# A change to a kernel

A Trainium2 kernel in raw Bass. Each change is traced through the code before it is run; then its result is given, and at the end why.

## The inputs

The reference program's inputs, by name, type and shape:

~~~text
x: float32 [3750, 256]
src: int32 [123750]
dst: int32 [123750]
edge_type_8: int32 [123750]
L0_gnn_conv_weights: float32 [8, 4, 256, 64]
L0_gnn_attn_l: float32 [8, 4, 64]
L0_gnn_attn_r: float32 [8, 4, 64]
L0_gnn_h_bias: float32 [256]
L0_ffn_gate_w: float32 [256, 8]
L0_ffn_gate_b: float32 [8]
L0_ffn_W1: float32 [8, 256, 512]
L0_ffn_b1: float32 [8, 512]
L0_ffn_W2: float32 [8, 512, 256]
L0_ffn_b2: float32 [8, 256]
~~~

## The kernel

This version passes the check below. Parts that the changes do not touch are left out, as marked.

~~~python
from contextlib import ExitStack
import concourse.bass as bass
from concourse import mybir
ALU = mybir.AluOpType
ACT = mybir.ActivationFunctionType
F32 = mybir.dt.float32
I32 = mybir.dt.int32
U32 = mybir.dt.uint32
AX_X = mybir.AxisListType.X
P = 128
SLOTS = 8
STATIC = 4
CHUNK = 64
RING = 6
BIN = 63
SEARCH = 198
MASKED = -1.0e30
EPS = 1e-5
SLOPE = 0.2
class Steps:
    def __init__(self, eng, sem, base=0):
        self.eng, self.sem, self.base, self.n = eng, sem, base, 0
    def did(self, ins):
        ins.then_inc(self.sem, 1)
        self.n += 1
    def wait(self, back=0):
        if self.n - back > 0 or not isinstance(self.base, int):
            self.eng.wait_ge(self.sem, self.base + (self.n - back))
def bc(ap, axis, n):
    ap = ap.unsqueeze(axis)
    shape = list(ap.shape)
    shape[axis] = n
    return ap.to_broadcast(shape)
# ... lines 34 to 38 left out
    for _ in range(3):
# ... lines 40 to 47 left out
def shift_steps(nc, st, out, block, diff, half, bits, width):
    src, bufs = block, (half, block, out)
    for i, by in enumerate((4, 2, 1)):
        n = width + by - 1
        dst = bufs[i][:, :, 0:n]
        st.did(nc.vector.tensor_tensor(diff[:, :, 0:n], src[:, :, by:by + n], src[:, :, 0:n], ALU.subtract))
        st.wait()
        st.did(nc.vector.tensor_tensor(diff[:, :, 0:n], diff[:, :, 0:n], bc(bits[i], 2, n), ALU.mult))
        st.wait()
        st.did(nc.vector.tensor_tensor(dst, diff[:, :, 0:n], src[:, :, 0:n], ALU.add))
        st.wait()
        src = bufs[i]
def build(nc, x, src, dst, etype, conv, attn_l, attn_r, h_bias, gate_w, gate_b, W1, b1, W2, b2, out):
    N, D = x.shape
    E = src.shape[0]
    R, H, _, HD = conv.shape
    NE, _, HID = W1.shape
    KD, KH = D // P, HID // P
    HC = HD + 1
    AGG = H * HC
    ROW = AGG + H
    TN = 125
    T = N // TN
    J = N // TN
    EJ = E // TN
    W = -(-N // P)
    LAST = N - (W - 1) * P
    NF = E // SEARCH
    BW = CHUNK + SLOTS
    NB = E // SLOTS + 2
    NB += -NB % 16
    GN = NB * SLOTS + BW
    NBINS = BIN + 1
    assert TN * T == N and TN * EJ == E and EJ % SEARCH == 0 and D == H * HD and R * H == 32
    table = nc.dram_tensor("table", (N * R, ROW), F32).ap()
    node_tab = nc.dram_tensor("node_tab", (N, D + R * H), F32).ap()
    first_d = nc.dram_tensor("first_d", (NF,), F32).ap()
    edge_row = nc.dram_tensor("edge_row", (GN,), F32)
# ... lines 86 to 92 stand in the diff
    with ctx:
        def sb(name, shape, dt=F32, stack=ctx):
            return stack.enter_context(nc.sbuf_tensor(name, shape, dt))
        ident = sb("ident", [P, P])
# ... lines 97 to 103 stand in the diff
def phase1(nc, sb, sem, env):
    (x, src, dst, etype, conv, attn_l, attn_r, h_bias, table, node_tab, first_d, edge_row, blocks, start_d,
     ranked, nb_d, ident, idx_all, typ_all, rank_sb, nb_row, slot_id) = (env[k] for k in (
# ... lines 107 to 109 left out
    N, D, E, R, H, HD, KD, HC, AGG, ROW, TN, T, J, EJ, W, NF, BW, NB, GN, NBINS = (env[k] for k in (
        "N", "D", "E", "R", "H", "HD", "KD", "HC", "AGG", "ROW", "TN", "T", "J", "EJ", "W", "NF", "BW", "NB", "GN",
        "NBINS"))
    RH = R * H
    FEAT = R * D
    BANK = 512
# ... lines 116 to 121 left out
    with ctx:
        def t(name, shape, dt=F32):
            return sb(name, shape, dt, ctx)
# ... lines 125 to 159 left out
        hot = scratch[0:TN, 0:NBINS * J].rearrange("p (b j) -> p b j", b=NBINS)
        run = t("run", [TN, NBINS, J])
# ... lines 162 to 173 left out
        dchunk = wide[0:TN, 0:J * SEARCH].bitcast(I32).rearrange("p (j e) -> p j e", j=J)
        blk, half, diff = (wide[:, i * W * BW:(i + 1) * W * BW].rearrange("p (w k) -> p w k", w=W) for i in range(3))
        zero_f = t("zero_f", [1, GN - E])
# ... lines 177 to 183 stand in the diff
        off_ps = ctx.enter_context(nc.psum_tensor("off_ps", [P, BANK], F32))
        x_in = [sem(f"x_in{g}") for g in range(T // GT)]
# ... lines 186 to 195 left out
        blk_ok, blk_in, nb_ok, nb_out, nb_in = (sem(n) for n in ("blk_ok", "blk_in", "nb_ok", "nb_out", "nb_in"))
# ... lines 197 to 205 left out
        def _(sp):
# ... lines 207 to 223 left out
            sp.dma_start(flat_rows[0:E].rearrange("(p e) -> p e", **flat), erow[:]).then_inc(erow_out, 16)
            sp.dma_start(flat_rows[E:GN].rearrange("(p e) -> p e", p=1), zero_f[:]).then_inc(erow_out, 16)
            sp.wait_ge(erow_out, 32)
            sp.dma_start(blocks, bass.AP(edge_row, 0, [[SLOTS, NB], [1, BW]])).then_inc(blocks_out, 16)
# ... lines 228 to 232 left out
            sp.dma_start(ranked[N:W * P, :], zeros[0:PAD, :]).then_inc(zero_out, 16)
            sp.wait_ge(zero_out, 16)
            sp.wait_ge(ranked_out, 16 * J)
# ... lines 236 to 244 stand in the diff
                sp.wait_ge(xb_ok, g + 1)
                sp.dma_start(node_tab.rearrange("(t p) d -> p t d", p=TN)[:, g * GT:(g + 1) * GT, 0:D],
# ... lines 247 to 253 left out
        def _(pool):
# ... lines 255 to 257 left out
            g.memset(edges_end[:], float(E)).then_inc(pool_const, 1)
            g.memset(ident[:], 0.0).then_inc(ident0, 1)
# ... lines 260 to 267 left out
            g.iota(slot_i[:], pattern=[[1, CHUNK]], base=0, channel_multiplier=0).then_inc(pool_const, 1)
            pool.wait_ge(chunk_ok, 1)
            for j in range(J):
                g.indirect_dma_start(dchunk[:, j, :], None, dst.rearrange("(c e) -> c e", e=SEARCH),
                                     bass.IndirectOffsetOnAxis(chunk_u[:, j:j + 1], 0)).then_inc(chunk_in[j // 10], 16)
# ... lines 273 to 279 left out
            for w in range(W):
                g.indirect_dma_start(blk[:, w, :], None, blocks,
                                     bass.IndirectOffsetOnAxis(blk_u[:, w:w + 1], 0)).then_inc(blk_in, 16)
            pool.wait_ge(blk_in, 16 * W)
        @block.vector
        def _(dve):
            v = nc.vector
            st = Steps(dve, dstep)
            def go(ins):
                st.did(ins)
                st.wait()
            go(v.memset(ones[:], 1.0))
            for i in range(2):
                for h in range(H):
                    v.memset(stage[i][:, :, h * HC + HD:h * HC + HD + 1], 1.0).then_inc(ones_ok, 1)
# ... lines 295 to 297 left out
            v.scalar_tensor_tensor(out=erow[:], in0=src_sb[:], scalar=float(R), in1=typ_sb[:], op0=ALU.mult,
                                   op1=ALU.add).then_inc(erow_ok, 1)
# ... lines 300 to 320 left out
            dve.sem_inc(wa_ok, 1)
# ... lines 322 to 340 left out
            v.scalar_tensor_tensor(out=start[:], in0=cnt[:], scalar=float(SEARCH), in1=inner[:], op0=ALU.mult,
                                   op1=ALU.add).then_inc(start_ok, 1)
# ... lines 343 to 351 left out
            v.tensor_tensor(bin_cnt[:], run[:, :, J - 1], bin_st[:], ALU.subtract).then_inc(bins_ok, 1)
# ... lines 353 to 364 left out
            def residual(g):
                dve.wait_ge(xn_ok, (g + 1) * GT)
                s = slice(g * GT, (g + 1) * GT)
                v.tensor_tensor(x_all[:, s, :], x_all[:, s, :], bc(hb[:], 1, GT), ALU.add).then_inc(xb_ok, 1)
            residual(0)
            residual(1)
# ... lines 371 to 378 stand in the diff
            go(v.tensor_copy(deg_r[:], rank_sb[:, :, 2]))
            dve.wait_ge(blk_in, 16 * W)
            shift_steps(nc, st, typ_all[:], blk, diff, half, [bit_f[:, i, :] for i in range(3)], CHUNK)
# ... lines 382 to 390 left out
        def _(act):
# ... lines 392 to 396 left out
            def normalize(i, par):
                act.wait_ge(norm_ok, i // GT + 1)
                a.activation(xn[par][:], x_all[:, bass.ds(i, 1), :].rearrange("p o d -> p (o d)"), ACT.Identity,
                             bias=nmr[:, bass.ds(i, 1)], scale=rstd[:, bass.ds(i, 1)]).then_inc(xn_ok, 1)
# ... lines 401 to 405 left out
            def evacuate(i, par, pair, ahead):
# ... lines 407 to 410 left out
                for b in range(FB):
# ... lines 412 to 414 left out
                    a.copy(stage[par][:, b * RB:(b + 1) * RB, 0:AGG].rearrange("p r (h c) -> p r h c", h=H)[:, :, :, 0:HD],
                           feat_ps[b][0:TN, :].rearrange("p (r h d) -> p r h d", r=RB, h=H)).then_inc(feat_free[b], 1)
# ... lines 417 to 429 left out
            act.wait_ge(ones_ok, 2 * H)
# ... lines 431 to 438 left out
        def _(pe):
            m = nc.tensor
            def transposes(i, par):
# ... lines 442 to 444 left out
                for k in range(KD):
                    last = m.transpose(tr_ps[par][:, k * TN:(k + 1) * TN], xn[par][:, k * P:(k + 1) * P],
                                       ident[0:TN, 0:TN])
                last.then_inc(tr_ok, 1)
            def products(i, par, ahead=True):
                pe.wait_ge(xnT_ok, i + 1)
                for b in range(FB):
# ... lines 452 to 455 left out
                    for k in range(KD):
                        last = m.matmul(feat_ps[b][0:TN, :], xnT[par][:, k, :], wc[:, k, b * BANK:(b + 1) * BANK],
                                        start=(k == 0), stop=(k == KD - 1))
                    last.then_inc(feat_ok, 1)
# ... lines 460 to 462 left out
                for k in range(KD):
                    last = m.matmul(score_ps[0:TN, 0:2 * RH], xnT[par][:, k, :], wa[:, k, :], start=(k == 0),
                                    stop=(k == KD - 1))
                last.then_inc(score_ok, 1)
# ... lines 467 to 483 left out
def phase2(nc, sb, sem, env):
    (W1, b1, W2, b2, gate_w, gate_b, out, table, node_tab, blocks, ident, idx_all, typ_all, rank_sb, nb_row,
     slot_id) = (env[k] for k in (
         "W1", "b1", "W2", "b2", "gate_w", "gate_b", "out", "table", "node_tab", "blocks", "ident", "idx_all",
         "typ_all", "rank_sb", "nb_row", "slot_id"))
    N, D, E, R, H, HD, HC, AGG, ROW, W, LAST, BW, NE, HID, KD, KH = (env[k] for k in (
        "N", "D", "E", "R", "H", "HD", "HC", "AGG", "ROW", "W", "LAST", "BW", "NE", "HID", "KD", "KH"))
# ... lines 491 to 502 stand in the diff
    b2s = sb("b2s", [NE, D])
    gw = sb("gw", [P, KD, NE])
    gb = sb("gb", [P, NE])
    idx_st = [sb(f"idx_st{i}", [P, CHUNK + 1], U32) for i in range(2)]
    node_row = [sb(f"node_row{i}", [P, D + RH]) for i in range(2)]
    xo = [sb(f"xo{i}", [P, D]) for i in range(2)]
# ... lines 509 to 524 stand in the diff
    hn = sb("hn", [P, D])
# ... lines 526 to 532 left out
    hT = [sb(f"hT{i}", [P, KH, P]) for i in range(2)]
# ... lines 534 to 549 left out
    xbit_i = sb("xbit_i", [P, 3], I32)
# ... lines 551 to 557 stand in the diff
    xdeg = sb("xdeg", [P, 1])
    xmask = sb("xmask", [P, CHUNK])
    def bank(name):
        return env["ctx"].enter_context(nc.psum_tensor(name, [P, 512], F32))
    hid_ps = [bank(f"hid_ps{i}") for i in range(2)]
    y_ps = [bank(f"y_ps{i}") for i in range(2)]
    agg_ps, gate_ps, zt_ps = bank("agg_ps"), bank("gate_ps"), bank("zt_ps")
    b2_ps = zt_ps[:, 256:256 + D]
    cwt_ps = gate_ps[0:NE, 128:256]
# ... lines 567 to 589 stand in the diff
    def windows(eng, window):
# ... lines 591 to 595 left out
    def alone(eng, passed):
        eng.sem_inc(passed, 1)
# ... lines 598 to 615 stand in the diff
                return
            with eng.If(left > s):
# ... lines 618 to 626 left out
    def _(sp):
        w1_v = W1.rearrange("e (k p) n -> p e k n", p=P)
        w2_v = W2.rearrange("e (k p) n -> p e k n", p=P)
        for e in range(NE):
            sp.dma_start(w1[:, e], w1_v[:, e]).then_inc(w_in, 16)
# ... lines 632 to 649 stand in the diff
    @block.gpsimd
    def _(pool):
        q = nc.gpsimd
        q.memset(er9[:], MASKED).then_inc(const_ok, 1)
# ... lines 654 to 671 stand in the diff
            q.indirect_dma_start(node_row[par][:], None, node_tab,
# ... lines 673 to 689 stand in the diff
                pool.wait_ge(xblk_ok, n)
                alone(pool, pool_passed)
                q.indirect_dma_start(xraw[:, 0, :], None, blocks,
                                     bass.IndirectOffsetOnAxis(xblk[:], 0)).then_inc(xblk_in, 16)
# ... lines 694 to 701 left out
        for i in range(2):
            pool.wait_ge(out_done[i], 16 * (W // 2))
    @block.vector
    def _(dve):
        v = nc.vector
        bt = Batches(dve, "dve")
        chunks = dve.alloc_register("dve_chunks")
        dve.reg_mov(chunks, 0)
        def stage(w, par):
            v.tensor_copy(idx_st[par][:, 0:CHUNK], idx_all[:, bass.ds(w, 1), :].rearrange("p o k -> p (o k)")
                          ).then_inc(stage_step, 1)
            dve.wait_ge(stage_step, w + 1)
            v.tensor_copy(idx_st[par][:, CHUNK:CHUNK + 1],
                          rank_sb[:, bass.ds(w, 1), 0]).then_inc(idx_staged, 1)
        def begin(w, par, half):
            st = Steps(dve, begin_step, w * N_BEGIN)
# ... lines 718 to 777 stand in the diff
            st.did(v.tensor_tensor(hn[:].rearrange("p (h d) -> p h d", h=H), acc[:, :, 0:HD], bc(r4[:], 2, HD),
                                   ALU.mult))
            st.wait()
            after(dve, out_done[par], half * 16)
            st.did(v.tensor_tensor(xo[par][:], hn[:], node_row[par][:, 0:D], ALU.add))
            st.wait()
            st.did(v.bn_stats(st6[:], xo[par][:]))
            st.wait()
            alone(dve, dve_passed)
            st.did(v.bn_aggr(mv2[:], st6[:]))
            st.wait()
            st.did(v.tensor_scalar(varp[:], mv2[:, 1:2], EPS, None, ALU.add))
            st.wait()
            rsqrt_steps(nc, st, rstd2[:], varp[:], tmp1[:])
            assert st.n == N_POST, st.n
            v.tensor_scalar(z[:], xo[par][:], mv2[:, 0:1], rstd2[:, 0:1], ALU.subtract, ALU.mult).then_inc(z_ok, 1)
        def gate_in_steps(u):
            st = Steps(dve, gate_step, u * N_GATE)
            dve.wait_ge(logit_ok, u + 1)
            st.did(v.tensor_tensor(lg[:], gate_ps[:, 0:NE], gb[:], ALU.add))
            st.wait()
            alone(dve, dve_passed)
            st.did(v.max(mx8[:], lg[:]))
            st.wait()
            v.tensor_scalar(nm[:], mx8[:, 0:1], -0.5, None, ALU.mult).then_inc(gate_in, 1)
            alone(dve, dve_passed)
            st.did(v.max_index(ix8[:], mx8[:], lg[:]))
            st.wait()
            st.did(v.tensor_copy(ixf[:], ix8[:, 0:2]))
            return st
        def gate_out_steps(u, st):
            dve.wait_ge(gden_ok, u + 1)
            st.did(v.reciprocal(gp[:], gden[:]))
            st.wait()
            st.did(v.tensor_scalar(gp[:], gp[:], 2.0, -1.0, ALU.mult, ALU.add))
            st.wait()
            st.did(v.tensor_reduce(gsum[:], gp[:], AX_X, ALU.add))
            st.wait()
            st.did(v.reciprocal(gsum[:], gsum[:]))
            st.did(v.tensor_scalar(gmask[:], slot_id[:, 0:NE], ixf[:, 0:1], None, ALU.is_equal))
            st.wait()
            st.did(v.scalar_tensor_tensor(out=gmask[:], in0=slot_id[:, 0:NE], scalar=ixf[:, 1:2], in1=gmask[:],
                                          op0=ALU.is_equal, op1=ALU.add))
            st.wait()
            st.did(v.tensor_scalar(gp[:], gp[:], gsum[:, 0:1], None, ALU.mult))
            st.wait()
            assert st.n == N_GATE, st.n
            v.tensor_tensor(cw[:], gp[:], gmask[:], ALU.mult).then_inc(cw_ok, 1)
        def mix_start(u, par):
            st = Steps(dve, mix_step, u * N_MIX)
            dve.wait_ge(cw_ok, u + 1)
            dve.wait_ge(z_ok, u + 1)
            dve.wait_ge(b2_ok, u + 1)
            st.did(v.tensor_tensor(xo[par][:], xo[par][:], b2_ps, ALU.add))
            return st
        def mix(u, par, p, st):
            dve.wait_ge(w2_ok, u * NE + 2 * p + 2)
            for e in (2 * p, 2 * p + 1):
                st.wait()
                st.did(v.scalar_tensor_tensor(out=xo[par][:], in0=y_ps[p % 2][:, (e % 2) * D:(e % 2 + 1) * D],
                                              scalar=cw[:, e:e + 1], in1=xo[par][:], op0=ALU.mult, op1=ALU.add))
            st.wait()
            dve.sem_inc(y_used, 1)
        def finish(u, par, st):
            assert st.n == N_MIX
            v.tensor_copy(oid[par][:], rank_sb[:, bass.ds(u, 1), 0]).then_inc(out_ok, 1)
        def further_chunk(w):
# ... lines 845 to 847 left out
            def go(ins):
                st.did(ins)
                st.wait()
# ... lines 851 to 855 left out
            dve.sem_inc(xblk_ok, 1)
            for i, by in enumerate((4, 2, 1)):
                go(v.tensor_scalar(xbit_i[:, i:i + 1], xst_i[:], by, None, ALU.bitwise_and))
            go(v.tensor_copy(xbit[:, :, 0], xbit_i[:]))
# ... lines 860 to 866 stand in the diff
            go(v.tensor_scalar(xmask[:], slot_id[:], xdeg[:, 0:1], None, ALU.is_ge))
            go(v.scalar_tensor_tensor(out=typ_cur[:], in0=xmask[:], scalar=float(R), in1=xlow[:], op0=ALU.mult,
                                      op1=ALU.add))
            go(v.tensor_scalar(typ_cur[:], typ_cur[:], float(R), None, ALU.min))
# ... lines 871 to 907 stand in the diff
                          par)
# ... lines 909 to 916 stand in the diff
        u = W - 1
        gate_out_steps(u, gate_in_steps(u))
        st = mix_start(u, 1)
# ... lines 920 to 923 left out
    def _(act):
# ... lines 925 to 927 left out
        act.dma_start(b2s[:], b2).then_inc(const_in, 16)
# ... lines 929 to 939 stand in the diff
        def gate_den(u):
            act.wait_ge(gate_in, u + 1)
# ... lines 942 to 987 stand in the diff
        t = nc.tensor
        bt = Batches(pe, "pe")
        def z_turn(u):
            pe.wait_ge(z_ok, u + 1)
            for k in range(KD):
                last = t.transpose(zt_ps[:, k * P:(k + 1) * P], z[:, k * P:(k + 1) * P], ident[:])
            last.then_inc(ztr_ok, 1)
            pe.wait_ge(zT_ok, u + 1)
# ... lines 996 to 1002 stand in the diff
                    for k in range(KD):
# ... lines 1004 to 1009 stand in the diff
                for k in range(KH):
                    last = t.matmul(y_ps[p % 2][:, (e % 2) * D:(e % 2 + 1) * D], hT[e % 2][:, k, :], w2[:, e, k, :],
                                    start=(k == 0), stop=(k == KH - 1))
                last.then_inc(w2_ok, 1)
        def cw_turn(u):
            pe.wait_ge(cw_ok, u + 1)
            t.transpose(cwt_ps, cw[:], ident[:]).then_inc(cwt_ok, 1)
# ... lines 1017 to 1047 stand in the diff
        pe.wait_ge(w_in2, 16 * NE)
        windows(pe, window)
# ... lines 1050 to 1060 stand in the diff
    import numpy as _np
    import concourse.bacc as _bacc
# ... lines 1063 to 1074 left out
~~~

## The check

Each version is built for the chip and then run in the instruction-level simulator with its race detector on. The run must end, and the outputs must be finite and agree with the reference within bounds. A version can fail by a data race, a semaphore race, a deadlock, NaN or inf, wrong values, a read of memory that it has not written, or a refusal by the build. The simulator fills memory that was never written with NaN and refuses most reads of bytes that still belong to an earlier tile.

## Change 1, to the kernel above

~~~diff
--- before.py
+++ after.py
@@ -86,7 +86,7 @@
     blocks = nc.dram_tensor("blocks", (NB, BW), F32).ap()
     start_d = nc.dram_tensor("start_d", (N + 1,), F32).ap()
     ranked = nc.dram_tensor("ranked", (W * P, 4), I32).ap()
-    nb_d = nc.dram_tensor("nb_d", (W,), I32).ap()
+    nb_d = nc.dram_tensor("nb_d", (W, 2), I32).ap()
     ctx = ExitStack()
     def sem(name):
         return ctx.enter_context(nc.semaphore(name))
@@ -97,7 +97,7 @@
         idx_all = sb("idx_all", [P, W, CHUNK], U32)
         typ_all = sb("typ_all", [P, W, CHUNK])
         rank_sb = sb("rank_sb", [P, W, 4], I32)
-        nb_row = sb("nb_row", [1, W], I32)
+        nb_row = sb("nb_row", [1, 2 * W], I32)
         slot_id = sb("slot_id", [P, CHUNK])
         phase1(nc, sb, sem, locals())
         phase2(nc, sb, sem, locals())
@@ -177,7 +177,7 @@
         deg_r = t("deg_r", [P, W])
         rank_w = t("rank_w", [W, P, 4], I32)
         mx = t("mx", [W, 1])
-        nb_i = t("nb_i", [W, 1], I32)
+        nb_i = t("nb_i", [W, 2], I32)
         feat_ps = [ctx.enter_context(nc.psum_tensor(f"feat_ps{b}", [P, BANK], F32)) for b in range(FB)]
         score_ps = ctx.enter_context(nc.psum_tensor("score_ps", [P, BANK], F32))
         tr_ps = [ctx.enter_context(nc.psum_tensor(f"tr_ps{i}", [P, BANK], F32)) for i in range(2)]
@@ -236,9 +236,9 @@
             sp.dma_start(rank_sb[:], ranked.rearrange("(w p) c -> p w c", p=P)).then_inc(rank_in, 16)
             sp.dma_start(rank_w[:], ranked.rearrange("(w p) c -> w p c", p=P)).then_inc(rank_in, 16)
             sp.wait_ge(nb_ok, 1)
-            sp.dma_start(nb_d.rearrange("(w o) -> w o", o=1), nb_i[:]).then_inc(nb_out, 16)
+            sp.dma_start(nb_d, nb_i[:]).then_inc(nb_out, 16)
             sp.wait_ge(nb_out, 16)
-            sp.dma_start(nb_row[:], nb_d.rearrange("(o w) -> o w", o=1)).then_inc(nb_in, 16)
+            sp.dma_start(nb_row[:], nb_d.rearrange("(o w) c -> o (w c)", o=1)).then_inc(nb_in, 16)
             sp.wait_ge(nb_in, 16)
             sp.wait_ge(blocks_out, 16)
             for g in range(T // GT):
@@ -371,8 +371,9 @@
             dve.wait_ge(rank_in, 32)
             v.tensor_scalar(blk_u[:].bitcast(I32), rank_sb[:, :, 1], 3, None, ALU.logical_shift_right).then_inc(blk_ok, 1)
             go(v.tensor_reduce(mx[:], rank_w[:, :, 2], AX_X, ALU.max))
-            go(v.tensor_scalar(nb_i[:], mx[:], float(SLOTS - 1 - SLOTS * STATIC), 0.0, ALU.add, ALU.max))
-            v.tensor_scalar(nb_i[:], nb_i[:], 3, None, ALU.logical_shift_right).then_inc(nb_ok, 1)
+            go(v.tensor_copy(nb_i[:, 1:2], mx[:]))
+            go(v.tensor_scalar(nb_i[:, 0:1], mx[:], float(SLOTS - 1 - SLOTS * STATIC), 0.0, ALU.add, ALU.max))
+            v.tensor_scalar(nb_i[:, 0:1], nb_i[:, 0:1], 3, None, ALU.logical_shift_right).then_inc(nb_ok, 1)
             for i, by in enumerate((4, 2, 1)):
                 go(v.tensor_scalar(bit_i[:, i, :], rank_sb[:, :, 1], by, None, ALU.bitwise_and))
                 go(v.tensor_scalar(bit_f[:, i, :], bit_i[:, i, :], 1.0 / by, None, ALU.mult))
@@ -491,12 +492,15 @@
     RH = R * H
     R1 = R + 1
     HALF = SLOTS // 2
+    NS = STATIC * SLOTS
     S1 = SLOTS + 1
     PAIRS = NE // 2
     assert PAIRS == STATIC and W % 2 == 0
-    N_FRONT, N_EX, N_ACC, N_BEGIN, N_POST, N_GATE, N_MIX, N_CHUNK = 7, 2, 2, 5, 22, 11, 1 + NE, 25
-    rows = sb("rows", [P, RING, SLOTS, ROW])
-    prod = sb("prod", [P, SLOTS, AGG])
+    N_FRONT, N_EX, N_BEGIN, N_POST, N_GATE, N_MIX = 7, 6, 4, 21, 11, 1 + NE
+    N_XFRONT, N_XEX, N_XACC, N_CHUNK = 7, 4, 1, 25
+    rows = [sb(f"rows{i}", [P, NS, ROW]) for i in range(2)]
+    xrows = sb("xrows", [P, 2, SLOTS, ROW])
+    xprod = sb("xprod", [P, HALF, AGG])
     w1 = sb("w1", [P, NE, KD, HID])
     w2 = sb("w2", [P, NE, KH, D])
     b1t = sb("b1t", [P, NE, KH])
@@ -509,16 +513,13 @@
     oid = [sb(f"oid{i}", [P, 1], U32) for i in range(2)]
     typ_cur = sb("typ_cur", [P, CHUNK])
     er9 = sb("er9", [P, H, R1])
-    hot9 = sb("hot9", [P, SLOTS, R1])
-    er_hot = sb("er_hot", [P, SLOTS, H, R1])
-    score = sb("score", [P, SLOTS, H])
-    ebuf = sb("ebuf", [P, H, S1])
+    hot9 = sb("hot9", [P, NS, R1])
+    er_hot = sb("er_hot", [P, NS, H, R1])
+    score = sb("score", [P, NS, H])
+    ebuf, diff, th, den, rden, ex = (sb(n, [P, H, NS]) for n in ("ebuf", "e_diff", "th", "den", "rden", "ex"))
+    xebuf, xdiff, xth, xden, xrden, xex = (sb(n, [P, H, S1]) for n in ("xebuf", "xdiff", "xth", "xden", "xrden",
+                                                                       "xex"))
     m_new = sb("m_new", [P, H])
-    diff = sb("e_diff", [P, H, S1])
-    th = sb("th", [P, H, S1])
-    den = sb("den", [P, H, S1])
-    rden = sb("rden", [P, H, S1])
-    ex = sb("ex", [P, H, S1])
     acc = sb("acc", [P, H, HC])
     r4 = sb("r4", [P, H])
     valid = sb("valid", [P, 1])
@@ -551,7 +552,7 @@
     xbit = sb("xbit", [P, 3, 1])
     xraw = sb("xraw", [P, 1, BW])
     xhalf = sb("xhalf", [P, 1, BW])
-    xdiff = sb("xdiff", [P, 1, BW])
+    xby = sb("xby", [P, 1, BW])
     xidx_f = sb("xidx_f", [P, 1, CHUNK])
     xidx = sb("xidx", [P, CHUNK], U32)
     xlow = sb("xlow", [P, CHUNK], I32)
@@ -567,23 +568,30 @@
     w_in, w_in2, const_in = sem("w_in"), sem("w_in2"), sem("const_in")
     const_ok = sem("const_ok")
     idx_staged = sem("idx_staged")
-    row_landed = [sem(f"row_landed{i}") for i in range(RING)]
-    rows_ready = sem("rows_ready")
+    row_landed = [[sem(f"row_landed{i}_{k}") for k in range(STATIC)] for i in range(2)]
+    xrow_landed = [sem(f"xrow_landed{i}") for i in range(2)]
+    last_ready = sem("last_ready")
+    xrows_ready = sem("xrows_ready")
+    cleared = sem("cleared")
     node_landed = [sem(f"node_landed{i}") for i in range(2)]
     diff_ok, th_ok, den_ok = sem("diff_ok"), sem("th_ok"), sem("den_ok")
-    weighted = sem("weighted")
+    xdiff_ok, xth_ok, xden_ok = sem("xdiff_ok"), sem("xth_ok"), sem("xden_ok")
     folded = sem("folded")
     agg_ok = sem("agg_ok")
+    acc_ok = sem("acc_ok")
+    xfolded, xagg_ok = sem("xfolded"), sem("xagg_ok")
     z_ok, ztr_ok, zT_ok = sem("z_ok"), sem("ztr_ok"), sem("zT_ok")
     logit_ok, gate_in, gth_ok, gden_ok, cw_ok, cwt_ok, cwT_ok, b2_ok = (sem(n) for n in (
         "logit_ok", "gate_in", "gth_ok", "gden_ok", "cw_ok", "cwt_ok", "cwT_ok", "b2_ok"))
     hid_ok, gelu_ok, w2_ok, y_used = sem("hid_ok"), sem("gelu_ok"), sem("w2_ok"), sem("y_used")
     out_ok, out_done = sem("out_ok"), [sem(f"out_done{i}") for i in range(2)]
     pool_passed, dve_passed = sem("pool_passed"), sem("dve_passed")
+    clear_step = sem("clear_step")
     xblk_ok, xblk_in, xidx_ok = sem("xblk_ok"), sem("xblk_in"), sem("xidx_ok")
-    (front_step, ex_step, acc_step, begin_step, post_step, gate_step, mix_step, chunk_step, stage_step) = (
-        sem(n) for n in ("front_step", "ex_step", "acc_step", "begin_step", "post_step", "gate_step", "mix_step",
+    (front_step, ex_step, begin_step, post_step, gate_step, mix_step, chunk_step, stage_step) = (
+        sem(n) for n in ("front_step", "ex_step", "begin_step", "post_step", "gate_step", "mix_step",
                          "chunk_step", "stage_step"))
+    xfront_step, xex_step, xacc_step = sem("xfront_step"), sem("xex_step"), sem("xacc_step")
     def after(eng, s, value):
         if not isinstance(value, int) or value > 0:
             eng.wait_ge(s, value)
@@ -598,18 +606,13 @@
     class Batches:
         def __init__(self, eng, name):
             self.eng = eng
-            self.total, self.before = eng.alloc_register(f"{name}_total"), eng.alloc_register(f"{name}_before")
+            self.total = eng.alloc_register(f"{name}_total")
             eng.reg_mov(self.total, 0)
-            eng.reg_mov(self.before, 0)
         def enter(self, w):
-            nb = self.eng.value_load(nb_row[0:1, bass.ds(w, 1)], min_val=0, max_val=E // SLOTS + 1 - STATIC) + STATIC
-            if isinstance(w, int) and w == 0:
-                return nb, 0, 0
-            g = self.eng.snap(self.total, min_val=STATIC)
-            return nb, g, (0 if isinstance(w, int) and w == 1 else self.eng.snap(self.before, min_val=STATIC))
+            more = self.eng.value_load(nb_row[0:1, bass.ds(w * 2, 1)], min_val=0, max_val=E // SLOTS + 1 - STATIC)
+            return more + STATIC, (0 if isinstance(w, int) and w == 0 else self.eng.snap(self.total, min_val=0))
         def leave(self, w, nb, g):
-            self.eng.reg_mov(self.before, g)
-            self.eng.reg_mov(self.total, nb + g)
+            self.eng.reg_mov(self.total, (nb - STATIC) + g)
     def further_batches(eng, nb, batch, chunk):
         def chain(s, c, left):
             if s == SLOTS:
@@ -632,18 +635,21 @@
             sp.dma_start(w2[:, e], w2_v[:, e]).then_inc(w_in2, 16)
         bt = Batches(sp, "sp")
         uses = [sp.alloc_register(f"uses{i}") for i in range(2)]
-        for r in uses:
+        last_uses = [sp.alloc_register(f"last_uses{i}") for i in range(2)]
+        for r in uses + last_uses:
             sp.reg_mov(r, 0)
+        def relay(use, landed, halved, ready):
+            sp.reg_add(use, use, 16 * HALF)
+            with sp.If(halved):
+                sp.reg_add(use, use, 16 * HALF)
+            sp.wait_ge(landed, sp.snap(use, min_val=16 * HALF))
+            sp.sem_inc(ready, 1)
         def window(w, par, half):
-            nb, g, _ = bt.enter(w)
-            for s in range(STATIC):
-                sp.wait_ge(row_landed[s], (w + 1) * (16 * SLOTS))
-                sp.sem_inc(rows_ready, 1)
+            nb, g = bt.enter(w)
+            degree = sp.value_load(nb_row[0:1, bass.ds(w * 2 + 1, 1)], min_val=0, max_val=E)
+            relay(last_uses[par], row_landed[par][STATIC - 1], degree > NS - HALF, last_ready)
             def batch(s, i, c):
-                u = uses[s % 2]
-                sp.reg_add(u, u, 16 * SLOTS)
-                sp.wait_ge(row_landed[STATIC + s % 2], sp.snap(u, min_val=16 * SLOTS))
-                sp.sem_inc(rows_ready, 1)
+                relay(uses[s % 2], xrow_landed[s % 2], degree > i * SLOTS + HALF, xrows_ready)
             further_batches(sp, nb, batch, lambda c: None)
             bt.leave(w, nb, g)
         windows(sp, window)
@@ -654,18 +660,19 @@
         bt = Batches(pool, "pool")
         chunks = pool.alloc_register("pool_chunks")
         pool.reg_mov(chunks, 0)
-        def gather(buf, idx, col):
-            for k in range(SLOTS):
-                q.indirect_dma_start(rows[:, buf, k, :], None, table,
+        def gather(buf, landed, idx, col, slots):
+            for k in slots:
+                q.indirect_dma_start(buf[:, k, :], None, table,
                                      bass.IndirectOffsetOnAxis(idx[:, col + k:col + k + 1], 0)
-                                     ).then_inc(row_landed[buf], 16)
+                                     ).then_inc(landed, 16)
         def scatter(v, par, n=P):
             pool.wait_ge(out_ok, v + 1)
             alone(pool, pool_passed)
             q.indirect_dma_start(out, bass.IndirectOffsetOnAxis(oid[par][0:n, :], 0), xo[par][0:n, :],
                                  None).then_inc(out_done[par], 16)
         def window(w, par, half):
-            nb, g, before = bt.enter(w)
+            nb, g = bt.enter(w)
+            degree = pool.value_load(nb_row[0:1, bass.ds(w * 2 + 1, 1)], min_val=0, max_val=E)
             pool.wait_ge(idx_staged, w + 1)
             after(pool, z_ok, w - 1)
             alone(pool, pool_passed)
@@ -673,17 +680,28 @@
                                  bass.IndirectOffsetOnAxis(idx_st[par][:, CHUNK:CHUNK + 1], 0)
                                  ).then_inc(node_landed[par], 16)
             for s in range(STATIC):
-                if not isinstance(w, int) or w > 0:
-                    pool.wait_ge(weighted, before + s + 1)
+                if s % 2 == 0 and (not isinstance(w, int) or w >= 2):
+                    pool.wait_ge(agg_ok, (w - 2) * 2 + (1 + s // 2))
                     alone(pool, pool_passed)
-                gather(s, idx_st[par], s * SLOTS)
+                if isinstance(w, int) and s == STATIC - 1:
+                    pool.wait_ge(cleared, 1)
+                lo = s * SLOTS
+                buf, landed = rows[par][:, lo:lo + SLOTS, :], row_landed[par][s]
+                if s < STATIC - 1:
+                    gather(buf, landed, idx_st[par], lo, range(SLOTS))
+                else:
+                    gather(buf, landed, idx_st[par], lo, range(HALF))
+                    with pool.If(degree > lo + HALF):
+                        gather(buf, landed, idx_st[par], lo, range(HALF, SLOTS))
             def batch(s, i, c):
-                if isinstance(c, int) and s < STATIC + 2:
-                    after(pool, weighted, g)
-                else:
-                    pool.wait_ge(weighted, i + (g - 1))
+                k = i - STATIC
+                pool.wait_ge(xfolded, g + (max(k, 1) + 1 if isinstance(k, int) else k + 1))
                 alone(pool, pool_passed)
-                gather(STATIC + s % 2, idx_st[par] if isinstance(c, int) else xidx, s * SLOTS)
+                idx = idx_st[par] if isinstance(c, int) else xidx
+                buf, landed, lo = xrows[:, s % 2], xrow_landed[s % 2], s * SLOTS
+                gather(buf, landed, idx, lo, range(HALF))
+                with pool.If(degree > i * SLOTS + HALF):
+                    gather(buf, landed, idx, lo, range(HALF, SLOTS))
             def chunk(c):
                 pool.reg_add(chunks, chunks, 1)
                 n = pool.snap(chunks, min_val=1)
@@ -718,60 +736,93 @@
             dve.wait_ge(node_landed[par], (half + 1) * 16)
             st.did(v.tensor_copy(er9[:, :, 0:R].rearrange("p h r -> p r h"),
                                  node_row[par][:, D:D + RH].rearrange("p (r h) -> p r h", r=R)))
-            st.did(v.memset(ebuf[:, :, SLOTS:S1], MASKED))
-            st.did(v.memset(acc[:], 0.0))
             st.did(v.memset(coff[:], 0.0))
             st.did(v.tensor_copy(typ_cur[:], typ_all[:, bass.ds(w, 1), :].rearrange("p o k -> p (o k)")))
+            st.did(v.tensor_scalar(valid[:], rank_sb[:, bass.ds(w, 1), 2], 0.0, None, ALU.is_gt))
             st.wait()
             assert st.n == N_BEGIN
-        def front(g, buf, col):
-            st = Steps(dve, front_step, g * N_FRONT)
-            after(dve, front_step, g * N_FRONT)
-            st.did(v.tensor_tensor(hot9[:], bc(typ_cur[:, col], 2, R1),
-                                   bc(slot_id[:, 0:R1], 1, SLOTS), ALU.is_equal))
-            st.wait()
-            st.did(v.tensor_tensor(er_hot[:], bc(er9[:], 1, SLOTS), bc(hot9[:], 2, H), ALU.mult))
-            st.wait()
-            st.did(v.tensor_reduce(score[:], er_hot[:], AX_X, ALU.add))
-            st.wait()
-            dve.wait_ge(rows_ready, g + 1)
-            st.did(v.tensor_tensor(score[:], score[:], rows[:, buf, :, AGG:ROW], ALU.add))
-            st.wait()
-            st.did(v.scalar_tensor_tensor(out=ebuf[:, :, 0:SLOTS].rearrange("p h k -> p k h"), in0=score[:],
-                                          scalar=SLOPE, in1=score[:], op0=ALU.mult, op1=ALU.max))
-            st.wait()
+        def scores(st, n, col, el, landed, out_e):
+            hot, eh, sc = hot9[:, 0:n], er_hot[:, 0:n], score[:, 0:n]
+            st.did(v.tensor_tensor(hot, bc(typ_cur[:, col], 2, R1), bc(slot_id[:, 0:R1], 1, n), ALU.is_equal))
+            st.wait()
+            st.did(v.tensor_tensor(eh, bc(er9[:], 1, n), bc(hot, 2, H), ALU.mult))
+            st.wait()
+            st.did(v.tensor_reduce(sc, eh, AX_X, ALU.add))
+            st.wait()
+            landed()
+            st.did(v.tensor_tensor(sc, sc, el, ALU.add))
+            st.wait()
+            st.did(v.scalar_tensor_tensor(out=out_e.rearrange("p h k -> p k h"), in0=sc, scalar=SLOPE, in1=sc,
+                                          op0=ALU.mult, op1=ALU.max))
+            st.wait()
+        def front(w, par, half):
+            st = Steps(dve, front_step, w * N_FRONT)
+            def landed():
+                for s in range(STATIC - 1):
+                    dve.wait_ge(row_landed[par][s], (half + 1) * (16 * SLOTS))
+                dve.wait_ge(last_ready, w + 1)
+            scores(st, NS, slice(0, NS), rows[par][:, :, AGG:ROW], landed, ebuf[:])
             st.did(v.tensor_reduce(m_new[:], ebuf[:], AX_X, ALU.max))
             st.wait()
-            v.tensor_tensor(diff[:], ebuf[:], bc(m_new[:], 2, S1), ALU.subtract).then_inc(diff_ok, 1)
-            dve.wait_ge(diff_ok, g + 1)
-            st.did(v.tensor_copy(ebuf[:, :, SLOTS], m_new[:]))
+            v.tensor_tensor(diff[:], ebuf[:], bc(m_new[:], 2, NS), ALU.subtract).then_inc(diff_ok, 1)
+            st.did(v.tensor_copy(xebuf[:, :, SLOTS], m_new[:]))
+            st.wait()
+            dve.wait_ge(diff_ok, w + 1)
             assert st.n == N_FRONT
-        def weigh(g, buf):
-            st = Steps(dve, ex_step, g * N_EX)
-            dve.wait_ge(den_ok, g + 1)
+        def exps(w):
+            st = Steps(dve, ex_step, w * N_EX)
+            dve.wait_ge(den_ok, w + 1)
             st.did(v.reciprocal(rden[:], den[:]))
             st.wait()
             st.did(v.tensor_scalar(ex[:], rden[:], 2.0, -1.0, ALU.mult, ALU.add))
             st.wait()
-            after(dve, agg_ok, g)
-            v.tensor_tensor(prod[:].rearrange("p k (h c) -> p k h c", h=H),
-                            rows[:, buf, :, 0:AGG].rearrange("p k (h c) -> p k h c", h=H),
-                            bc(ex[:, :, 0:SLOTS].rearrange("p h k -> p k h"), 3, HC), ALU.mult).then_inc(weighted, 1)
-            dve.wait_ge(weighted, g + 1)
-            v.tensor_tensor(prod[:, 0:HALF], prod[:, 0:HALF], prod[:, HALF:SLOTS], ALU.add).then_inc(folded, 1)
-        def accumulate(g):
-            st = Steps(dve, acc_step, g * N_ACC)
-            after(dve, acc_step, g * N_ACC)
-            st.did(v.tensor_tensor(acc[:], acc[:], bc(ex[:, :, SLOTS], 2, HC), ALU.mult))
-            st.wait()
-            dve.wait_ge(agg_ok, g + 1)
-            st.did(v.tensor_tensor(acc[:], acc[:], agg_ps[:, 0:AGG].rearrange("p (h c) -> p h c", h=H), ALU.add))
-            assert st.n == N_ACC
-        def post(w, par, half, g_end):
+            return st
+        def weigh(w, par, s, st):
+            lo = s * SLOTS
+            r = rows[par][:, lo:lo + SLOTS, 0:AGG].rearrange("p k (h c) -> p k h c", h=H)
+            st.did(v.tensor_tensor(r, r, bc(ex[:, :, lo:lo + SLOTS].rearrange("p h k -> p k h"), 3, HC), ALU.mult))
+            if s % 2:
+                st.wait()
+                a, b = (rows[par][:, i:i + SLOTS, 0:AGG] for i in (lo - SLOTS, lo))
+                v.tensor_tensor(a, a, b, ALU.add).then_inc(folded, 1)
+            if s == STATIC - 1:
+                assert st.n == N_EX
+        def take(w):
+            dve.wait_ge(agg_ok, w * 2 + 2)
+            v.tensor_copy(acc[:], agg_ps[:, 0:AGG].rearrange("p (h c) -> p h c", h=H)).then_inc(acc_ok, 1)
+            dve.wait_ge(acc_ok, w + 1)
+        def further(j, buf, col):
+            st = Steps(dve, xfront_step, j * N_XFRONT + 1)
+            st.wait()
+            scores(st, SLOTS, col, xrows[:, buf, :, AGG:ROW], lambda: dve.wait_ge(xrows_ready, j + 1),
+                   xebuf[:, :, 0:SLOTS])
+            st.did(v.tensor_reduce(m_new[:], xebuf[:], AX_X, ALU.max))
+            st.wait()
+            v.tensor_tensor(xdiff[:], xebuf[:], bc(m_new[:], 2, S1), ALU.subtract).then_inc(xdiff_ok, 1)
+            dve.wait_ge(xdiff_ok, j + 1)
+            st.did(v.tensor_copy(xebuf[:, :, SLOTS], m_new[:]))
+            assert st.n == N_XFRONT
+            st = Steps(dve, xex_step, j * N_XEX + 1)
+            dve.wait_ge(xden_ok, j + 1)
+            st.did(v.reciprocal(xrden[:], xden[:]))
+            st.wait()
+            st.did(v.tensor_scalar(xex[:], xrden[:], 2.0, -1.0, ALU.mult, ALU.add))
+            st.wait()
+            r = xrows[:, buf, :, 0:AGG].rearrange("p k (h c) -> p k h c", h=H)
+            st.did(v.tensor_tensor(r, r, bc(xex[:, :, 0:SLOTS].rearrange("p h k -> p k h"), 3, HC), ALU.mult))
+            st.wait()
+            v.tensor_tensor(xprod[:], xrows[:, buf, 0:HALF, 0:AGG], xrows[:, buf, HALF:SLOTS, 0:AGG], ALU.add
+                            ).then_inc(xfolded, 1)
+            st.did(v.tensor_tensor(acc[:], acc[:], bc(xex[:, :, SLOTS], 2, HC), ALU.mult))
+            st.wait()
+            assert st.n == N_XEX
+            dve.wait_ge(xagg_ok, j + 1)
+            v.tensor_tensor(acc[:], acc[:], agg_ps[:, 0:AGG].rearrange("p (h c) -> p h c", h=H), ALU.add
+                            ).then_inc(xacc_step, N_XACC)
+            dve.wait_ge(xacc_step, j + 2)
+        def post(w, par, half):
             st = Steps(dve, post_step, w * N_POST)
-            dve.wait_ge(acc_step, g_end * N_ACC)
             st.did(v.reciprocal(r4[:], acc[:, :, HD]))
-            st.did(v.tensor_scalar(valid[:], rank_sb[:, bass.ds(w, 1), 2], 0.0, None, ALU.is_gt))
             st.wait()
             st.did(v.tensor_scalar(r4[:], r4[:], valid[:, 0:1], None, ALU.mult))
             st.wait()
@@ -860,7 +911,7 @@
             for i, by in enumerate((4, 2)):
                 go(v.tensor_scalar(xbit[:, i, :], xbit[:, i, :], 1.0 / by, None, ALU.mult))
             dve.wait_ge(xblk_in, n * 16 + 16)
-            shift_steps(nc, st, xidx_f[:], xraw[:], xdiff[:], xhalf[:], [xbit[:, i, :] for i in range(3)], CHUNK)
+            shift_steps(nc, st, xidx_f[:], xraw[:], xby[:], xhalf[:], [xbit[:, i, :] for i in range(3)], CHUNK)
             go(v.tensor_copy(xidx[:], xidx_f[:, 0, :]))
             go(v.tensor_scalar(xlow[:], xidx[:].bitcast(I32), R - 1, None, ALU.bitwise_and))
             go(v.tensor_tensor(xdeg[:], rank_sb[:, one, 2], coff[:], ALU.subtract))
@@ -871,37 +922,36 @@
             assert st.n == N_CHUNK, st.n
             dve.sem_inc(xidx_ok, 1)
         def window(w, par, half):
-            nb, g, _ = bt.enter(w)
+            nb, g = bt.enter(w)
             u, upar = w - 1, 1 - par
             ffn = not isinstance(w, int) or w > 0
             begin(w, par, half)
-            for s in range(STATIC):
-                front(g + s, s, slice(s * SLOTS, (s + 1) * SLOTS))
-                if ffn and s == 0:
-                    gate = gate_in_steps(u)
-                if ffn and s == 1:
-                    st = mix_start(u, upar)
-                if ffn and s >= 1:
-                    mix(u, upar, s - 1, st)
-                if s:
-                    accumulate(g + (s - 1))
-                weigh(g + s, s)
-                if ffn and s == 0:
-                    gate_out_steps(u, gate)
+            front(w, par, half)
+            if ffn:
+                gate = gate_in_steps(u)
+            st = exps(w)
+            if ffn:
+                gate_out_steps(u, gate)
+            weigh(w, par, 0, st)
+            weigh(w, par, 1, st)
+            if ffn:
+                xo_st = mix_start(u, upar)
+                mix(u, upar, 0, xo_st)
+            weigh(w, par, 2, st)
+            weigh(w, par, 3, st)
+            if ffn:
+                mix(u, upar, 1, xo_st)
+                mix(u, upar, 2, xo_st)
+            take(w)
             with dve.If(nb > STATIC):
-                with dve.Fori(STATIC - 1, nb - 1) as last:
-                    i = dve.snap(last + 1, min_val=STATIC)
+                with dve.Fori(STATIC, nb) as i:
                     with dve.If(6 < (SLOTS - 1) - (i & (SLOTS - 1))):
                         further_chunk(w)
-                    buf = STATIC + (i & 1)
-                    front(g + i, buf, bass.ds((i & (SLOTS - 1)) * SLOTS, SLOTS))
-                    accumulate(g + last)
-                    weigh(g + i, buf)
-            accumulate(g + nb - 1)
-            post(w, par, half, g + nb)
+                    further(i - STATIC + g, i & 1, bass.ds((i & (SLOTS - 1)) * SLOTS, SLOTS))
+            post(w, par, half)
             if ffn:
-                mix(u, upar, PAIRS - 1, st)
-                finish(u, upar, st)
+                mix(u, upar, PAIRS - 1, xo_st)
+                finish(u, upar, xo_st)
             if not isinstance(w, int):
                 with dve.If(w < W - 2):
                     stage(nc.s_assert_within(w + 2, 2, W - 1, skip_runtime_bounds_check_because="the If bounds it"),
@@ -909,8 +959,16 @@
             else:
                 stage(w + 2, par)
             bt.leave(w, nb, g)
+        for s in (xfront_step, xex_step, xacc_step):
+            dve.sem_inc(s, 1)
+        dve.sem_inc(xfolded, 2)
         stage(0, 0)
         stage(1, 1)
+        v.memset(rows[0][:, NS - HALF:NS, :], 0.0).then_inc(clear_step, 1)
+        v.memset(rows[1][:, NS - HALF:NS, :], 0.0).then_inc(clear_step, 1)
+        v.memset(xrows[:, :, HALF:SLOTS, :], 0.0).then_inc(clear_step, 1)
+        dve.wait_ge(clear_step, 3)
+        dve.sem_inc(cleared, 1)
         dve.wait_ge(const_ok, 1)
         dve.wait_ge(const_in, 64)
         windows(dve, window)
@@ -929,11 +987,11 @@
         act.dma_start(b1t[:], b1.rearrange("e (m p) -> p e m", p=P), allow_slow_non_contiguous=True).then_inc(const_in, 16)
         act.wait_ge(const_in, 64)
         bt = Batches(act, "act")
-        def den_of(g):
-            act.wait_ge(diff_ok, g + 1)
-            a.activation(th[:], diff[:], ACT.Tanh, scale=0.5).then_inc(th_ok, 1)
-            act.wait_ge(th_ok, g + 1)
-            a.activation(den[:], th[:], ACT.Copy, bias=1.0, scale=-1.0).then_inc(den_ok, 1)
+        def den_of(n, d, d_ok, t, t_ok, out, out_ok):
+            act.wait_ge(d_ok, n + 1)
+            a.activation(t[:], d[:], ACT.Tanh, scale=0.5).then_inc(t_ok, 1)
+            act.wait_ge(t_ok, n + 1)
+            a.activation(out[:], t[:], ACT.Copy, bias=1.0, scale=-1.0).then_inc(out_ok, 1)
         def z_in(u):
             act.wait_ge(ztr_ok, u + 1)
             a.copy(zT[:], zt_ps[:, 0:D].rearrange("p (k n) -> p k n", k=KD)).then_inc(zT_ok, 1)
@@ -942,46 +1000,45 @@
             a.activation(gth[:], lg[:], ACT.Tanh, bias=nm[:, 0:1], scale=0.5).then_inc(gth_ok, 1)
             act.wait_ge(gth_ok, u + 1)
             a.activation(gden[:], gth[:], ACT.Copy, bias=1.0, scale=-1.0).then_inc(gden_ok, 1)
-        def gelus(u, p):
-            for e in (2 * p, 2 * p + 1):
-                act.wait_ge(hid_ok, u * NE + e + 1)
-                after(act, w2_ok, u * NE + e - 1)
-                for m in range(KH):
-                    last = a.activation(hT[e % 2][:, m, :], hid_ps[e % 2][:, m * P:(m + 1) * P], ACT.Gelu,
-                                        bias=b1t[:, e, m:m + 1])
-                    if m < KH - 1:
-                        last.then_inc(gelu_ok, 1)
-                last.then_inc(gelu_ok, 1)
+        def gelu(u, e):
+            act.wait_ge(hid_ok, u * NE + e + 1)
+            after(act, w2_ok, u * NE + e - 1)
+            for m in range(KH):
+                a.activation(hT[e % 2][:, m, :], hid_ps[e % 2][:, m * P:(m + 1) * P], ACT.Gelu,
+                             bias=b1t[:, e, m:m + 1]).then_inc(gelu_ok, 1)
         def cwt_in(u):
             act.wait_ge(cwt_ok, u + 1)
             a.copy(cwT[:], cwt_ps).then_inc(cwT_ok, 1)
         def window(w, par, half):
-            nb, g, _ = bt.enter(w)
+            nb, g = bt.enter(w)
             ffn = not isinstance(w, int) or w > 0
             u = w - 1
             if ffn:
                 z_in(u)
-            for s in range(STATIC):
-                den_of(g + s)
-                if ffn and s == 0:
-                    gate_den(u)
-                if ffn and s < PAIRS - 1:
-                    gelus(u, s)
-                if ffn and s == 0:
-                    cwt_in(u)
+                gelu(u, 0)
+            den_of(w, diff, diff_ok, th, th_ok, den, den_ok)
+            if ffn:
+                gate_den(u)
+                for e in range(1, 4):
+                    gelu(u, e)
+                cwt_in(u)
+                for e in range(4, NE - 2):
+                    gelu(u, e)
             with act.If(nb > STATIC):
                 with act.Fori(STATIC, nb) as i:
-                    den_of(g + i)
+                    den_of(i - STATIC + g, xdiff, xdiff_ok, xth, xth_ok, xden, xden_ok)
             if ffn:
-                gelus(u, PAIRS - 1)
+                for e in range(NE - 2, NE):
+                    gelu(u, e)
             bt.leave(w, nb, g)
         windows(act, window)
         u = W - 1
         z_in(u)
+        gelu(u, 0)
         gate_den(u)
-        for p in range(PAIRS):
-            gelus(u, p)
-            if p == 0:
+        for e in range(1, NE):
+            gelu(u, e)
+            if e == 3:
                 cwt_in(u)
     @block.tensor
     def _(pe):
@@ -996,7 +1053,7 @@
             for k in range(KD):
                 last = t.matmul(gate_ps[:, 0:NE], zT[:, k, :], gw[:, k, :], start=(k == 0), stop=(k == KD - 1))
             last.then_inc(logit_ok, 1)
-        def experts(u, p):
+        def hidden(u, p):
             for e in (2 * p, 2 * p + 1):
                 after(pe, gelu_ok, (u * NE + e - 1) * KH)
                 for m in range(KH):
@@ -1004,6 +1061,7 @@
                         last = t.matmul(hid_ps[e % 2][:, m * P:(m + 1) * P], w1[:, e, k, m * P:(m + 1) * P],
                                         zT[:, k, :], start=(k == 0), stop=(k == KD - 1))
                 last.then_inc(hid_ok, 1)
+        def second(u, p):
             after(pe, y_used, u * PAIRS + p - 1)
             for e in (2 * p, 2 * p + 1):
                 pe.wait_ge(gelu_ok, (u * NE + e + 1) * KH)
@@ -1017,31 +1075,42 @@
         def b2_term(u):
             pe.wait_ge(cwT_ok, u + 1)
             t.matmul(b2_ps, cwT[:], b2s[:], start=True, stop=True).then_inc(b2_ok, 1)
-        def sums(g):
-            pe.wait_ge(folded, g + 1)
-            after(pe, acc_step, g * N_ACC)
+        def sums(w, par, half):
+            pe.wait_ge(folded, w * 2 + (half + 1))
+            for k in range(SLOTS):
+                last = t.matmul(agg_ps[:, 0:AGG], ident[:], rows[par][:, 2 * half * SLOTS + k, 0:AGG],
+                                start=(half == 0 and k == 0), stop=(half == 1 and k == SLOTS - 1))
+            last.then_inc(agg_ok, 1)
+        def further_sums(j, w):
+            pe.wait_ge(xfolded, j + 3)
+            pe.wait_ge(acc_ok, w + 1)
+            pe.wait_ge(xacc_step, j + 1)
             for k in range(HALF):
-                last = t.matmul(agg_ps[:, 0:AGG], ident[:], prod[:, k, :], start=(k == 0), stop=(k == HALF - 1))
-            last.then_inc(agg_ok, 1)
+                last = t.matmul(agg_ps[:, 0:AGG], ident[:], xprod[:, k, :], start=(k == 0), stop=(k == HALF - 1))
+            last.then_inc(xagg_ok, 1)
         def window(w, par, half):
-            nb, g, _ = bt.enter(w)
+            nb, g = bt.enter(w)
             ffn = not isinstance(w, int) or w > 0
             u = w - 1
             if ffn:
                 z_turn(u)
-            for s in range(STATIC):
-                if ffn and s == 1:
-                    b2_term(u)
-                if ffn and s < PAIRS - 1:
-                    experts(u, s)
-                if ffn and s == 0:
-                    cw_turn(u)
-                sums(g + s)
+                hidden(u, 0)
+                second(u, 0)
+                hidden(u, 1)
+                cw_turn(u)
+                second(u, 1)
+                b2_term(u)
+            sums(w, par, 0)
+            if ffn:
+                hidden(u, 2)
+                second(u, 2)
+            sums(w, par, 1)
             with pe.If(nb > STATIC):
                 with pe.Fori(STATIC, nb) as i:
-                    sums(g + i)
+                    further_sums(i - STATIC + g, w)
             if ffn:
-                experts(u, PAIRS - 1)
+                hidden(u, 3)
+                second(u, 3)
             bt.leave(w, nb, g)
         pe.wait_ge(const_in, 64)
         pe.wait_ge(w_in, 16 * NE)
@@ -1050,11 +1119,12 @@
         u = W - 1
         z_turn(u)
         for p in range(PAIRS):
+            hidden(u, p)
+            if p == 1:
+                cw_turn(u)
+            second(u, p)
             if p == 1:
                 b2_term(u)
-            experts(u, p)
-            if p == 0:
-                cw_turn(u)
 _INS = ['x', 'src', 'dst', 'edge_type_8', 'L0_gnn_conv_weights', 'L0_gnn_attn_l', 'L0_gnn_attn_r', 'L0_gnn_h_bias',
         'L0_ffn_gate_w', 'L0_ffn_gate_b', 'L0_ffn_W1', 'L0_ffn_b1', 'L0_ffn_W2', 'L0_ffn_b2']
 def kernel(**inputs):
~~~

### Trace

1. Hunks in order.
- `nb_d` and `nb_i` become (W, 2) and `nb_row` [1, 2W]. The DMA out and the DMA back are reshaped.
- Phase 1 puts the window's maximum degree in column 1 of `nb_i`.
- Phase 2 constants change. The ring becomes `rows[2]` of 32 slots, plus `xrows`, `xprod` and a second set of x-named score tiles.
- `xdiff` of the chunk code becomes `xby`.
- Semaphores: `row_landed[2][4]`, `xrow_landed`, `last_ready`, `xrows_ready`, `cleared`, `xfolded`, `xagg_ok`, `acc_ok` and step semaphores.
- `Batches` counts further batches only.
- SP gets `relay`. Pool skips half gathers by degree. DVE scores 32 slots at once, weighs in place and folds in pairs.
- ACT has `gelu` per expert. PE splits `experts` into `hidden` and `second`, and `sums` reads `rows`.

2. Phase 1. The copy to `nb_i[:, 1:2]` reads `mx` after `go` waited. The next two instructions touch only column 0, and each is ordered by `go`. `nb_ok` comes last, and by then `go` has waited for the copy. `"(o w) c -> o (w c)"` puts count w at 2w and degree at 2w+1. The loads use `w * 2` and `w * 2 + 1`, at most 2W-1. Closed.

3. Counts.
- `begin`: er9, coff, typ_cur, valid = 4.
- `front`: five in `scores`, reduce, copy = 7.
- `exps` and `weigh`: 2 + 4 = 6, asserted at s = 3.
- `further`: 5+1+1 = 7, then reciprocal, scale, product, acc product = 4.
- `post` loses `valid`, so 22 becomes 21.

All agree.

4. Further steps at j = 0. `Steps(dve, xfront_step, j*7+1)` waits for 1, given by the early `dve.sem_inc(s, 1)`. After seven steps it is 8, and j = 1 waits for 8. `xacc_step` starts at 1, PE waits j+1 = 1, the add makes 2, and DVE waits j+2 = 2. `xfolded` starts at 2, the fold makes 3, and PE waits j+3 = 3. The values fit for later j as well.

5. Can Pool overwrite an `xrows` buffer in use? The wait is g+max(k,1)+1. At k = 0 it is g+2, so all g earlier batches are folded, even if the last window ended on buffer 0. At k = 1 it is also g+2. At k = 2 it is g+3, so batch g+0 is folded, the one that used this buffer. At k = 4 in a later chunk it is g+5, so batch g+2 is folded. Scores and products on that buffer precede the fold with `st.wait()`. Closed by that formula.

6. Main rows. The s = 1 fold writes slots 0..7 from 0..7 and 8..15. `sums(w, par, 0)` reads `2*0*8+k`. The s = 3 fold writes 16..23, and `sums(..., 1)` reads 16+k. At w = 2 Pool waits `agg_ok` 1 before slots 0..15 and 2 before 16..31. DVE's reads of 8..15 preceded the `folded` increment on which PE waited. The matmul group has start only at half 0, k = 0, and stop at the end. Between halves PE writes only hid and y banks, so nothing clears the `agg_ps` bits.

7. Skipped gathers. If degree <= 28, slots 28..31 are not written. Is the first read of them NaN? `v.memset(rows[0][:, NS - HALF:NS, :], 0.0)` and its twin run before DVE signals `cleared`. Pool waits for it at s = 3 of windows 0 and 1, so the memset cannot clobber a gather. Later windows see old rows already scaled by ex. Their score columns are untouched and finite. The type of such a slot is R, so the score gains -1e30 and ex is 0. For a degree-0 node ex is 1 over finite rows, the 28 gathered ones keep a denominator of at least 28, and `valid` zeroes the result. `xrows` halves are cleared by the third memset before `cleared`, which Pool passes before any further batch. No NaN.

8. Completion counts. Pool tests `degree > lo + HALF` with lo = 24, SP tests `degree > NS - HALF` = 28: the same. Both add 64, then 64 more. For further batches both use `i * SLOTS + HALF`. `last_uses[par]` follows `row_landed[par][3]` cumulatively, and the w+2 gather waits for `agg_ok` of w, hence after SP's wait. DVE waits (half+1)*128 for s = 0..2. No other increment can meet these early.

9. `agg_ps`. `take` waits `agg_ok` 2w+2, copies, and waits `acc_ok`. `further_sums` waits `acc_ok` w+1 and `xacc_step` j+1 before writing. The next `sums` waits for a fold that DVE issues after those waits. No bank collision. `xprod` is rewritten only after `xagg_ok` of the previous batch.

10. DVE without a direct wait: the last `xebuf[:, :, SLOTS]` copy of `further` is not waited on through `xfront_step` before the next window's `front` rewrites `m_new` and that column. Is that a race? The fold issued after it increments `xfolded`. PE answers with `xagg_ok`, on which DVE waits. VectorE's queue is strict FIFO by the Trainium skill (PSUM page), and that fold is held behind own-step waits on later instructions. The earlier code has the same shape: `begin` memset `ebuf[:, :, SLOTS:S1]` after the last `front` copy with only later instructions' semaphores between. A residual doubt stays, small.

11. Deadlock, window w with u = w-1.
- PE: z_turn, hidden 0, second 0 (needs gelu 0 and 1), hidden 1, cw_turn, second 1, b2, sums 0, hidden 2, second 2, sums 1.
- ACT: z_in, gelu 0, den_of, gate_den, gelu 1..3, cwt_in, gelu 4, 5.
- DVE: front, gate_in, exps, gate_out, weigh 0 and 1, mix_start, mix 0, weigh 2 and 3, mix 1, 2, take.

den_of needs only `front`. gate_den needs `gate_in`, issued before `exps`. gelu 2 and 3 need hidden 1, which follows second 0. cwt_in needs cw_turn, which PE reaches before second 1. second 2 needs `y_used` 4u+1, given by mix 0. mix 0 needs weigh 1 and b2, both earlier. second 3 needs 4u+2, given by mix 1. No cycle. The epilogue has PE p = 1 as hidden, cw_turn, second, b2_term, with ACT's cwt_in after gelu 3: also open.

12. Shared banks: `cwt_ps` lies in `gate_ps` and is written after `cw_ok`, by when `lg` has been read. `b2_ps` lies in `zt_ps`, after z_in through `cwT_ok`. The next z_turn waits `z_ok`, after mix_start's add was waited for. Closed.

13. Operands and space. The products are [P, 8, H, HC] as before, `er_hot` has the same rank with 32 slots, and all new tiles are SBUF fp32. If D is 256 and R is 8, ROW is 264: `rows` 67.6 KB, `xrows` 16.9 KB and `xprod` 4.2 KB replace 59 KB. Net growth is near 40 KB with the score tiles. Weights take at most about 64 KB. depends This is the chief build risk.

14. Weighing. No fault was found. The riskiest access is the read of ungathered slots 28..31, closed by the memsets with `pool.wait_ge(cleared, 1)`. The remaining doubts are SBUF space and the indirect ordering of step 10. The forecast is a pass.

Verdict before the run: it passes the check (chance of passing: 77 in 100).

### Result

The version passed the check.

## Why change 1 passed

A near version failed with a data race:

~~~text
RaceCondition: Single-core race (core 0)
WRITE(xrows) without proper synchronization with prior op WRITE(xrows) that updates xrow_landed0 to 144, but this WRITE only waited on xrow_landed0 >= 128. Both are SDMA packets (numbered per (queue, engine) ring, over the whole run, in the order their producers registered them): prior is packets on SWDGE queue 0 (qPoolDynamic) engines 0,1,2,3,4,5,6,7,8,9,10,11,12,13,14,15 (#139 on engine 0); current is packets on SWDGE queue 0 (qPoolDynamic) engines 0,1,2,3,4,5,6,7,8,9,10,11,12,13,14,15 (#180 on engine 0): same ring (engine 0), but no packet from #139 up to (not including) #180 carries DMB or [cut]
[cut]
~~~

From that version to this one (the hunks that bear on the fault; 4 others are left out):

~~~diff
--- before.py
+++ after.py
@@ -690,14 +692,15 @@
                 else:
                     gather(buf, landed, idx_st[par], lo, range(HALF))
-                    gather_if(degree > lo + HALF, lo + HALF + 1 > degree, buf, landed, idx_st[par], lo,
-                              range(HALF, SLOTS))
+                    with pool.If(degree > lo + HALF):
+                        gather(buf, landed, idx_st[par], lo, range(HALF, SLOTS))
             def batch(s, i, c):
-                pool.wait_ge(xfolded, i + g - (STATIC - 1) if not isinstance(i, int) else g + (i - STATIC + 1))
+                k = i - STATIC
+                pool.wait_ge(xfolded, g + (max(k, 1) + 1 if isinstance(k, int) else k + 1))
                 alone(pool, pool_passed)
                 idx = idx_st[par] if isinstance(c, int) else xidx
                 buf, landed, lo = xrows[:, s % 2], xrow_landed[s % 2], s * SLOTS
                 gather(buf, landed, idx, lo, range(HALF))
-                last = i * SLOTS + HALF
-                gather_if(degree > last, last + 1 > degree, buf, landed, idx, lo, range(HALF, SLOTS))
+                with pool.If(degree > i * SLOTS + HALF):
+                    gather(buf, landed, idx, lo, range(HALF, SLOTS))
             def chunk(c):
                 pool.reg_add(chunks, chunks, 1)
~~~

The place most likely to break was the first further batch of a window, which gathers into `xrows[:, 0]` while the previous window's last further batch may still be using that buffer. `dve.sem_inc(xfolded, 2)` starts the count at 2, so a wait for g+2 means that all g earlier batches are folded, and g+1 means only g-1.

This version waits for `g + (max(k, 1) + 1 ...)`, which is g+2 at k = 0. The near version waited for `i + g - (STATIC - 1)`, which is g+1 at i = 4. For k = 1 and above both formulas give g+k+1, so only k = 0 differs. The hunk also replaces `gather_if`, whose body is not printed; the shorter wait is enough by itself to make the reported fault.

If the previous window ended on buffer 0, its batch g-1 was left out of the near version's wait. The message fits this. In the version printed here a batch adds 128 to `xrow_landed0`, or 64 when its second half is skipped. If the first batch on that buffer was a full one, 144 is the first gather of the second batch on it, and the later write had waited only for the first, `>= 128`. One window with three further batches may have come first, so that g = 3 and the wait was for 4. The message does not name the windows.

The rule comes from the message: a DMA's write needs proper synchronization, here a wait, that covers an earlier DMA's write of the same bytes. The Trainium skill's DMA page agrees that the same engine or queue does not order two DMAs. Neither version was run on a chip.

The trace in hindsight. The forecast was right. Step 5 decided it: at k = 0 the wait is g+2, "even if the last window ended on buffer 0", which is exactly the case the near version missed.

Step 13 took D = 256 and R = 8 and did not form the whole sum. The pass settles that the tiles fit. Step 10's doubt about the last `xebuf[:, :, SLOTS]` copy is settled for the detector: it reported no race there. What a chip does with it is not run.

To carry over. When a buffer pair is indexed by a count that restarts in each window, while the release semaphore runs on over all windows, check the first use in a window against a previous window that ended on the same buffer, with the semaphore's starting value included.
